# A change to a kernel

A Trainium2 kernel in raw Bass for eight cores. Each change is traced through the code before it is run; then its result is given, and at the end why.

## The inputs

The reference program's inputs, by name, type and shape, before any split over the cores:

~~~text
x: float32 [4, 2048, 512]
ctx_1024: float32 [4, 77, 512]
mask_BxSxS2_ik0: int32 [4, 2048, 77]
L0_xattn_Wq: float32 [512, 512]
L0_xattn_bq: float32 [512]
L0_xattn_Wk: float32 [512, 512]
L0_xattn_bk: float32 [512]
L0_xattn_Wv: float32 [512, 512]
L0_xattn_bv: float32 [512]
L0_xattn_Wo: float32 [512, 512]
L0_xattn_bo: float32 [512]
L0_ffn_w_fc: float32 [2048, 512]
L0_ffn_b_fc: float32 [2048]
L0_ffn_w_proj: float32 [512, 2048]
L0_ffn_b_proj: float32 [512]
~~~

## The kernel

This version passes the check below. Parts that the changes do not touch are left out, as marked.

~~~python
from contextlib import ExitStack
import concourse.bass as bass
import numpy as np
from concourse import mybir
ALU = mybir.AluOpType
ACT = mybir.ActivationFunctionType
AX = mybir.AxisListType
F32 = mybir.dt.float32
BF16 = mybir.dt.bfloat16
I16 = mybir.dt.int16
I32 = mybir.dt.int32
P = 128
E = 512
HID = 2048
B, S, S2 = 4, 2048, 77
CORES = 8
CORE_ROWS = B * S // CORES
TILES = 4
GROUPS = CORE_ROWS // (TILES * P)
ALL_TILES = GROUPS * TILES
KC = E // P
HC = HID // P
BLK = 32
PAD = BLK + 1
WIDE = HID
HALF = WIDE // 2
TURNS = HALF // P
W_RING = 3
HQT_RING = 4
HID_RING = 4
LN_EPS = 1e-5
M_BITS = 3
EXP_BITS = 0x7F800000
EXP_BITS_HI = 0x7F80
LEAST = 2.0 ** -126
MASKED = -3.0e38
CONSTS = (-0.5, LN_EPS, -1.0)
UNSCALE = 2.0 ** (-2 * M_BITS)
ATTN_SCALE = 1.0 / float(np.sqrt(np.float32(E)))
STREAM = (
    ("wfc", 0), ("wfc", 1), ("wfc", 2), ("wfc", 3), ("wp", 0), ("x", 0), ("x", 1), ("wp", 1), ("hid", 0),
    ("wp", 2), ("x", 2), ("hid", 1), ("wp", 3), ("x", 3), ("hid", 2), ("hid", 3), ("hid", 4),
    ("hid", 5), ("hid", 6), ("hid", 7),
)
STEP = {job: i for i, job in enumerate(STREAM)}
HALVES = [1 if kind == "x" else 2 for kind, _ in STREAM]
W_JOBS = [job for job in STREAM if job[0] in ("wfc", "wp")]
JOBS = [("k", m) for m in range(KC)] + [("key_bias", 0)] + [("keys", m) for m in range(KC)] + [("key_mean", 0)] + \
       [("xT0", t) for t in range(TILES)] + [("v", m) for m in range(KC)] + [("xT1", t) for t in range(TILES)]
JOB = {job: j for j, job in enumerate(JOBS)}
JOB_BANKS = 4
AT_ONCE = 4
LAST = 2
KEEP_WARM = (18, 6)
WARM = 24
def halves_before(i):
    return sum(HALVES[:i])
def parts_before(i):
    return i + max(0, i - (len(STREAM) - LAST))
def halves_through(job):
    return halves_before(STEP[job] + 1)
def need(eng, semaphore, count):
    if count > 0:
        eng.wait_ge(semaphore, count)
def spread(ap, n):
    p, b = ap.shape
    return ap.rearrange("p (b o) -> p b o", o=1).broadcast_to([p, b, n])
def xattn_ffn(nc, x, mask, ctxT, WkT, WqN, WvT, WoT, bq, bk, bv, bo, w_fc, b_fc, w_proj, b_proj, out):
    with ExitStack() as ctx:
        def sb(name, shape, dt):
            return ctx.enter_context(nc.sbuf_tensor(name, shape, dt))
        def ps(name, shape, dt):
            return ctx.enter_context(nc.psum_tensor(name, shape, dt))
        def sem(name):
            return ctx.enter_context(nc.semaphore(name))
        ident = sb("ident", [P, P], F32)
        identb = sb("identb", [P, P], BF16)
# ... lines 78 to 80 left out
        wfcT = sb("wfcT", [P, KC, HID], BF16)
        wpT = sb("wpT", [P, HC, E], BF16)
        bfc = sb("bfc", [P, HID], F32)
        bproj = sb("bproj", [P, E], F32)
        bo_rep = sb("bo_rep", [S2, E], F32)
        bk_col = sb("bk_col", [P, KC], F32)
        bv_col = sb("bv_col", [P, KC], F32)
# ... lines 88 to 96 left out
        xin = [sb(f"xin{g}", [P, TILES, E], F32) for g in range(GROUPS)]
# ... lines 98 to 103 left out
        sc = [sb(f"sc{g}", [P, TILES, S2], F32) for g in range(GROUPS)]
        nmax = sb("nmax", [P, ALL_TILES], F32)
        ssum = sb("ssum", [P, ALL_TILES], F32)
        rsum = sb("rsum", [P, ALL_TILES], F32)
        live = sb("live", [P, 3, ALL_TILES], F32)
        probsT = [sb(f"probsT{g}", [S2, TILES * P], F32) for g in range(GROUPS)]
        x1 = [sb(f"x1_{g}", [P, TILES, E], F32) for g in range(GROUPS)]
# ... lines 111 to 123 left out
        q_val = sb("q_val", [P, 2, WIDE], BF16)
        xqT = sb("xqT", [P, ALL_TILES, KC, P], BF16)
        hqT = sb("hqT", [P, HQT_RING, HC, P], BF16)
        proj_sb = sb("proj_sb", [P, 2, E], F32)
        xT = [hid[HID_RING - GROUPS + g].rearrange("p b j -> p (b j)")[:, 0:TILES * E]
              .rearrange("p (t c r) -> p t c r", t=TILES, c=KC) for g in range(GROUPS)]
        wk = xT[1].rearrange("p t c r -> p (t c r)").rearrange("p (c f) -> p c f", c=KC)
# ... lines 131 to 137 left out
        av_banks = (attn_ps, proj_ps)
        proj_banks = (proj_ps, attn_ps)
# ... lines 140 to 142 left out
        rows_in, bo_loaded, bias_in = sem("rows_in"), sem("bo_loaded"), sem("bias_in")
# ... lines 144 to 153 left out
        ln1_stats, ln1_mv, ln1_var, rstd1_ready = (sem(n) for n in ("ln1_stats", "ln1_mv", "ln1_var", "rstd1_ready"))
        sc_done, sc_scaled = sem("sc_done"), sem("sc_scaled")
        pt_done, probs_ready, av_done, av_out = (sem(n) for n in ("pt_done", "probs_ready", "av_done", "av_out"))
        sc_masked, sc_max, sc_ready, exp_done = (sem(n) for n in ("sc_masked", "sc_max", "sc_ready", "exp_done"))
        any_key, live_step, live_ready = sem("any_key"), sem("live_step"), sem("live_ready")
        sum_done, sum_live, rsum_ready = sem("sum_done"), sem("sum_live"), sem("rsum_ready")
        x1_done = sem("x1_done")
        ln2_stats, ln2_mv, ln2_var, ln2_rstd, ln2_ready = (
            sem(n) for n in ("ln2_stats", "ln2_mv", "ln2_var", "ln2_rstd", "ln2_ready"))
        xn_done, x1b_done = sem("xn_done"), sem("x1b_done")
        q_max, q_guard, q_scale, q_int, q_done = (sem(n) for n in ("q_max", "q_guard", "q_scale", "q_int", "q_done"))
        turned, turned_out = sem("turned"), sem("turned_out")
        seeded, fc_done, staged = sem("seeded"), sem("fc_done"), sem("staged")
        proj_done, proj_out, res_done, last_done = (sem(n) for n in ("proj_done", "proj_out", "res_done", "last_done"))
        stored = [sem(f"stored{i}") for i in range(2)]
        x_g = x.rearrange("(g p t) e -> g p t e", p=P, t=TILES)
        out_g = out.rearrange("(g p t) e -> g p t e", p=P, t=TILES)
# ... lines 171 to 173 left out
        def tile_of(T):
            return T // TILES, T % TILES
        block = ctx.enter_context(nc.Block())
        @block.sync
        def _(sp):
            def load_weights(n):
                kind, u = W_JOBS[n]
                if n >= W_RING:
                    sp.wait_ge(q_int, STEP[W_JOBS[n - W_RING]] + 1)
                slot = w_in[:, n % W_RING, :]
                if n < len(parts_loaded):
                    for r, semaphore in enumerate(parts_loaded[n]):
                        sp.dma_start(slot[:, r * E:(r + 1) * E], wfc_g[u][:, r, :]).then_inc(semaphore, 16)
                else:
                    source = (wfc_g if kind == "wfc" else wp_g)[u]
                    sp.dma_start(slot.rearrange("p (r k) -> p r k", k=E), source).then_inc(w_loaded[n % W_RING], 16)
            def load_rows(g):
                if g == 0:
                    sp.dma_start(xin[g][:, 0:2, :], x_g[g][:, 0:2, :]).then_inc(x_ahead, 16)
                    sp.dma_start(xin[g][:, 2:TILES, :], x_g[g][:, 2:TILES, :]).then_inc(x_loaded[g], 16)
                else:
                    sp.dma_start(xin[g][:, :, :], x_g[g]).then_inc(x_loaded[g], 16)
                sp.dma_start(mask_in[g][:, :], mask_g[g]).then_inc(mask_loaded[g], 16)
            load_weights(0)
            sp.dma_start(ctx_in[:, :, :], ctxT).then_inc(ctx_loaded, 16)
            sp.dma_start(wk, WkT).then_inc(wk_loaded, 16)
            for a, b in ((bk_col, bk), (bq_col, bq), (bv_col, bv)):
                sp.dma_start(a[:, :], b).then_inc(rows_in, 16)
            load_weights(1)
            sp.dma_start(wq, WqN).then_inc(wq_loaded, 16)
            load_rows(0)
            load_weights(2)
            sp.dma_start(bo_rep[:, :], bo.rearrange("(a n) -> a n", a=1).broadcast_to([S2, E])).then_inc(bo_loaded, 16)
            load_weights(3)
            sp.dma_start(wv, WvT).then_inc(wv_loaded, 16)
            sp.dma_start(wo, WoT).then_inc(wo_loaded, 16)
            load_rows(1)
            load_weights(4)
            sp.dma_start(bfc[:, :], b_fc.rearrange("(a n) -> a n", a=1).broadcast_to([P, HID])).then_inc(bias_in, 16)
            sp.dma_start(bproj[:, :], b_proj.rearrange("(a n) -> a n", a=1).broadcast_to([P, E])).then_inc(bias_in, 16)
            for n in range(5, len(W_JOBS)):
                load_weights(n)
            for T in range(ALL_TILES):
                g, t = tile_of(T)
                if T < ALL_TILES - 1:
                    sp.wait_ge(res_done, T + 1)
                else:
                    sp.wait_ge(last_done, 1)
                sp.dma_start(out_g[g][:, t, :], x1[g][:, t, :]).then_inc(stored[T % 2], 16)
            for s in stored:
                sp.wait_ge(s, 16 * (ALL_TILES // 2))
        @block.gpsimd
        def _(pool):
            def mask_bias(g):
                pool.wait_ge(mask_step, g + 1)
                pool.wait_ge(job_out, JOB["key_bias", 0] + 1)
                nc.gpsimd.tensor_tensor(
                    mask_add[g][:, :, :], mask_add[g][:, :, :],
                    key_bias[:, :].rearrange("p (o k) -> p o k", o=1).broadcast_to([P, TILES, S2]), ALU.add)\
                    .then_inc(mask_ready, 1)
# ... lines 234 to 239 left out
            def inverse_root1(g):
                r = slice(g * TILES, (g + 1) * TILES)
                pool.wait_ge(ln1_mv, (g + 1) * TILES)
                nc.gpsimd.tensor_tensor(var1[:, r], mv1[:, r, 1], consts[:, 1:2].broadcast_to([P, TILES]), ALU.add)\
                    .then_inc(ln1_var, 1)
                pool.wait_ge(ln1_var, g + 1)
                nc.gpsimd.tensor_tensor(rstd1[:, r], var1[:, r], consts[:, 0:1].broadcast_to([P, TILES]), ALU.pow)\
                    .then_inc(rstd1_ready, 1)
            def scores_masked(g):
                pool.wait_ge(sc_scaled, g + 1)
                pool.wait_ge(mask_ready, g + 1)
                nc.gpsimd.tensor_tensor(sc[g][:, :, :], sc[g][:, :, :], mask_add[g][:, :, :], ALU.add)\
                    .then_inc(sc_masked, 1)
            def scores_less_max(g):
                pool.wait_ge(sc_max, g + 1)
                nc.gpsimd.tensor_tensor(sc[g][:, :, :], sc[g][:, :, :],
                                        spread(nmax[:, g * TILES:(g + 1) * TILES], S2), ALU.add).then_inc(sc_ready, 1)
            def alive(g):
                r = slice(g * TILES, (g + 1) * TILES)
                pool.wait_ge(any_key, g + 1)
                nc.gpsimd.tensor_tensor(live[:, 1, r], live[:, 0, r], consts[:, 2:3].broadcast_to([P, TILES]), ALU.pow)\
                    .then_inc(live_step, 1)
                pool.wait_ge(live_step, g + 1)
                nc.gpsimd.tensor_tensor(live[:, 2, r], live[:, 1, r], live[:, 0, r], ALU.mult).then_inc(live_ready, 1)
            def residual(g, t):
                pool.wait_ge(av_out, g * TILES + t + 1)
                r = x1[g][:, t, :]
                nc.gpsimd.tensor_tensor(r, r, xin[g][:, t, :], ALU.add).then_inc(x1_done, 1)
            def inverse_root2(n):
                r = slice(2 * n, 2 * n + 2)
                pool.wait_ge(ln2_mv, 2 * n + 2)
                nc.gpsimd.tensor_tensor(var2[:, r], mv2[:, r, 1], consts[:, 1:2].broadcast_to([P, 2]), ALU.add)\
                    .then_inc(ln2_var, 1)
                nc.gpsimd.tensor_tensor(nmean2[:, r], mv2[:, r, 0], consts[:, 2:3].broadcast_to([P, 2]), ALU.mult)\
                    .then_inc(ln2_var, 1)
                pool.wait_ge(ln2_var, 2 * n + 2)
                nc.gpsimd.tensor_tensor(rstd2[:, r], var2[:, r], consts[:, 0:1].broadcast_to([P, 2]), ALU.pow)\
                    .then_inc(ln2_rstd, 1)
                pool.wait_ge(ln2_rstd, n + 1)
                nc.gpsimd.tensor_tensor(shift2[:, r], nmean2[:, r], rstd2[:, r], ALU.mult).then_inc(ln2_ready, 1)
            def add_bias(T):
                g, t = tile_of(T)
                pool.wait_ge(xn_done, T + 1)
                if T == 0:
                    pool.wait_ge(bias_in, 2 * 16)
                nc.gpsimd.tensor_tensor(x1[g][:, t, :], x1[g][:, t, :], bproj[:, :], ALU.add).then_inc(x1b_done, 1)
            def result(T):
                g, t = tile_of(T)
                pool.wait_ge(proj_out, T + 1)
                pool.wait_ge(x1b_done, T + 1)
                r = x1[g][:, t, :]
                nc.gpsimd.tensor_tensor(r, r, proj_sb[:, T % 2, :], ALU.add).then_inc(res_done, 1)
            nc.gpsimd.memset(ident[:, :], 0.0).then_inc(ident_step, 1)
            pool.wait_ge(ident_step, 1)
            nc.gpsimd.affine_select(out=ident[:, :], in_=ident[:, :], compare_op=ALU.not_equal, fill=1.0,
                                    base=0, pattern=[[-1, P]], channel_multiplier=1).then_inc(ident_ready, 1)
            nc.gpsimd.memset(minus_mean[:, :], -1.0 / E).then_inc(mean_ready, 1)
            pool.wait_ge(const_ready, 1)
            inverse_root1(0)
            centre_keys()
            mask_bias(0)
            scores_masked(0)
            scores_less_max(0)
            alive(0)
            mask_bias(1)
            inverse_root1(1)
            for t in range(TILES):
                residual(0, t)
            inverse_root2(0)
            scores_masked(1)
            inverse_root2(1)
            scores_less_max(1)
            alive(1)
            for t in range(TILES):
                residual(1, t)
            inverse_root2(2)
            inverse_root2(3)
            for T in range(TILES):
                add_bias(T)
            for T in range(ALL_TILES - 1):
                result(T)
                if T + TILES < ALL_TILES:
                    add_bias(T + TILES)
        @block.scalar
        def _(act):
            def job_away(kind, n):
                j = JOB[kind, n]
                act.wait_ge(job_done, j + 1)
                bank = job_banks[j % JOB_BANKS]
                keys = bank[:, 0:S2]
                if kind == "k":
                    o = nc.scalar.activation(kT[:, n, :], keys, ACT.Identity, bias=bk_col[:, n:n + 1])
                elif kind == "key_bias":
                    o = nc.scalar.activation(key_bias[:, :], keys, ACT.Copy, scale=ATTN_SCALE)
                elif kind == "keys":
                    o = nc.scalar.activation(keysT[:, n, :], keys, ACT.Copy, scale=ATTN_SCALE)
                elif kind == "key_mean":
                    o = nc.scalar.activation(key_mean[:, :], keys, ACT.Copy)
                elif kind == "v":
                    o = nc.scalar.activation(vT[:, n, :], keys, ACT.Identity, bias=bv_col[:, n:n + 1])
                else:
                    g = int(kind[-1])
                    o = nc.scalar.activation(xT[g][:, n, :, :].rearrange("p c r -> p (c r)"), bank, ACT.Copy)
                o.then_inc(job_out, 1)
# ... lines 344 to 365 left out
                        dst = hqT[:, n % HQT_RING, h * TURNS:(h + 1) * TURNS, :]
                        src = src[:, :].rearrange("p (c r) -> p c r", r=P)
                    nc.scalar.activation(dst, src, ACT.Copy).then_inc(turned_out, 1)
            def exps(g):
                act.wait_ge(sc_ready, g + 1)
                nc.scalar.activation(sc[g][:, :, :], sc[g][:, :, :], ACT.Exp).then_inc(exp_done, 1)
            def probs_out(g):
                act.wait_ge(pt_done, g + 1)
                nc.scalar.activation(probsT[g][:, :], proj_ps[0:S2, :], ACT.Copy).then_inc(probs_ready, 1)
            def attn_out(g, t):
                T = g * TILES + t
                if t == 0:
                    act.wait_ge(rsum_ready, g + 1)
                act.wait_ge(av_done, T + 1)
                nc.scalar.activation(x1[g][:, t, :], av_banks[t % 2][:, :], ACT.Identity, scale=rsum[:, T:T + 1])\
                    .then_inc(av_out, 1)
            def normalize(n):
                act.wait_ge(ln2_ready, n + 1)
                if n >= 2:
                    act.wait_ge(q_int, STEP["x", n - 2] + 1)
                for T in (2 * n, 2 * n + 1):
                    g, t = tile_of(T)
                    blocks = slice(T % 2 * (E // BLK), (T % 2 + 1) * (E // BLK))
                    nc.scalar.activation(xn[n % 2][:, blocks, 0:BLK],
                                         x1[g][:, t, :].rearrange("p (b j) -> p b j", j=BLK), ACT.Identity,
                                         bias=shift2[:, T:T + 1], scale=rstd2[:, T:T + 1]).then_inc(xn_done, 1)
            def seed(T, u):
                if T > 0:
                    act.wait_ge(staged, 2 * (T - 1) + u + 1)
                nc.scalar.activation(fc_ps[u][:, :], bfc[:, u * HALF:(u + 1) * HALF], ACT.Copy, scale=1.0 / UNSCALE)\
                    .then_inc(seeded, 1)
            def gelu(T, halves=range(2)):
                if 0 in halves and T >= HID_RING:
                    act.wait_ge(q_int, STEP["hid", T - HID_RING] + 1)
                elif 0 in halves and T >= HID_RING - GROUPS:
                    act.wait_ge(pads_ready, T - (HID_RING - GROUPS) + 1)
                blocks = HALF // BLK
                for u in halves:
                    act.wait_ge(fc_done, 2 * T + u + 1)
                    nc.scalar.activation(hid[T % HID_RING][:, u * blocks:(u + 1) * blocks, 0:BLK],
                                         fc_ps[u][:, :].rearrange("p (b j) -> p b j", j=BLK), ACT.Gelu, scale=UNSCALE)\
                        .then_inc(staged, 1)
                    if T + 1 < ALL_TILES:
                        seed(T + 1, u)
            def projected(T):
                act.wait_ge(proj_done, T + 1)
                need(act, res_done, T - 1)
                nc.scalar.activation(proj_sb[:, T % 2, :], proj_banks[T % 2][:, :], ACT.Copy, scale=UNSCALE).then_inc(proj_out, 1)
            act.wait_ge(const_ready, 1)
            nc.scalar.activation(table[:, :], consts[:, 0:1], ACT.Exp)
            act.wait_ge(rows_in, 3 * 16)
            for m in range(KC):
                job_away("k", m)
            turn_away(("wfc", 0))
# ... lines 420 to 432 left out
            probs_out(0)
            job_away("xT1", 2)
            job_away("xT1", 3)
            for t in range(TILES):
                attn_out(0, t)
            turn_away(("wfc", 3))
            normalize(0)
            normalize(1)
            exps(1)
            nc.scalar.activation(table[:, :], consts[:, 0:1], ACT.Gelu)
            turn_away(("wp", 0))
            act.wait_ge(bias_in, 2 * 16)
            act.wait_ge(primed, 1)
            seed(0, 0)
            turn_away(("x", 0))
            seed(0, 1)
            probs_out(1)
            gelu(0)
            turn_away(("x", 1))
            attn_out(1, 0)
            attn_out(1, 1)
            gelu(1)
            attn_out(1, 2)
            attn_out(1, 3)
            turn_away(("wp", 1))
            gelu(2, (0,))
            normalize(2)
# ... lines 460 to 483 left out
            projected(5)
            turn_away(("hid", 7))
            projected(6)
        @block.tensor
        def _(pe):
            def turn(job, half=None):
                i = STEP[job]
                pe.wait_ge(q_done, parts_before(i) + 1)
                for h in range(HALVES[i]) if half is None else (half,):
                    k = halves_before(i) + h
                    if h > 0 and i >= len(STREAM) - LAST:
                        pe.wait_ge(q_done, parts_before(i) + 2)
                    need(pe, turned_out, k - 1)
                    for j in range(TURNS):
                        col = h * HALF + j * P
                        mm = nc.tensor.transpose(turn_ps[k % 2][:, j * P:(j + 1) * P], q_val[:, i % 2, col:col + P],
                                                 identb[:, :])
                    mm.then_inc(turned, 1)
            def job(kind, n):
                j = JOB[kind, n]
                need(pe, job_out, j - JOB_BANKS + 1)
                bank = job_banks[j % JOB_BANKS]
                if kind in ("xT0", "xT1"):
                    g = int(kind[-1])
                    for c in range(KC):
                        mm = nc.tensor.transpose(bank[:, c * P:(c + 1) * P], xin[g][:, n, c * P:(c + 1) * P], ident[:, :])
                else:
                    for c in range(KC):
                        if kind == "k":
                            left, right = wk[:, c, n * P:(n + 1) * P], ctx_in[:, c, :]
                        elif kind == "key_bias":
                            left, right = bq_col[:, c:c + 1].broadcast_to([P, P]), kT[:, c, :]
                        elif kind == "keys":
                            left, right = wq[:, c, n * P:(n + 1) * P], kT[:, c, :]
                        elif kind == "key_mean":
                            left, right = minus_mean[:, :].broadcast_to([P, P]), keysT[:, c, :]
                        else:
                            left, right = wv[:, c, n * P:(n + 1) * P], ctx_in[:, c, :]
                        mm = nc.tensor.matmul(bank[:, 0:S2], left, right, start=(c == 0), stop=(c == KC - 1))
                mm.then_inc(job_done, 1)
# ... lines 524 to 537 left out
                                              start=(c == 0), stop=(c == KC - 1))
                mm.then_inc(sc_done, 1)
            def probs_turned(g):
                pe.wait_ge(exp_done, g + 1)
                if g == 0:
                    pe.wait_ge(vals_ready, 1)
                else:
                    pe.wait_ge(av_out, g * TILES)
                for t in range(TILES):
                    mm = nc.tensor.transpose(proj_ps[0:S2, t * P:(t + 1) * P], sc[g][:, t, :], ident[:, :])
                mm.then_inc(pt_done, 1)
            def attend(g, t):
                if t < 2:
                    pe.wait_ge(probs_ready, g + 1)
                else:
                    pe.wait_ge(av_out, g * TILES + t - 1)
                nc.tensor.matmul(av_banks[t % 2][:, :], probsT[g][:, t * P:(t + 1) * P], vals[:, :],
                                 start=True, stop=True).then_inc(av_done, 1)
            def warm(products):
                for _ in range(products):
                    nc.tensor.matmul(attn_ps[:, :], identb[:, :],
                                     identb[:, :].rearrange("p (o n) -> p o n", o=1).broadcast_to([P, E // P, P]),
                                     start=True, stop=True)
# ... lines 561 to 567 left out
            def fc(T, halves=range(2)):
                pe.wait_ge(turned_out, halves_through(("x", T // 2)))
                for u in halves:
                    pe.wait_ge(seeded, 2 * T + u + 1)
                    for j in range(HALF // E):
                        cols = slice(u * HALF + j * E, u * HALF + (j + 1) * E)
                        for c in range(KC):
                            mm = nc.tensor.matmul(fc_ps[u][:, j * E:(j + 1) * E], xqT[:, T, c, :], wfcT[:, c, cols],
                                                  start=False, stop=(c == KC - 1), skip_group_check=True)
                    mm.then_inc(fc_done, 1)
            def proj(T, quarters=range(HC // KC)):
                bank = proj_banks[T % 2]
                for u in quarters:
                    if u == 0 and T < 2:
                        pe.wait_ge(av_out, ALL_TILES)
                    elif u == 0:
                        pe.wait_ge(proj_out, T - 1)
                    if T < 2:
                        pe.wait_ge(turned_out, halves_through(("wp", u)))
                    pe.wait_ge(turned_out, halves_before(STEP["hid", T]) + u // 2 + 1)
                    for c in range(u * KC, (u + 1) * KC):
                        mm = nc.tensor.matmul(bank[:, :], hqT[:, T % HQT_RING, c, :], wpT[:, c, :],
                                              start=(c == 0), stop=(c == HC - 1))
                if HC // KC - 1 in quarters:
                    mm.then_inc(proj_done, 1)
            pe.wait_ge(const_ready, 1)
# ... lines 594 to 612 left out
            for t in range(TILES):
                job("xT0", t)
            scores(0)
            pe.wait_ge(wv_loaded, 16)
            for m in range(KC):
                job("v", m)
            turn(("wfc", 2))
# ... lines 620 to 623 left out
            probs_turned(0)
            job("xT1", 2)
            job("xT1", 3)
            attend(0, 0)
            attend(0, 1)
            turn(("wfc", 3))
            attend(0, 2)
# ... lines 631 to 633 left out
            turn(("wp", 0))
            pe.wait_ge(sc_scaled, GROUPS)
            warm(KEEP_WARM[0])
            turn(("x", 0))
            probs_turned(1)
            warm(KEEP_WARM[1])
            fc(0)
            turn(("x", 1))
            attend(1, 0)
            attend(1, 1)
            fc(1)
            attend(1, 2)
# ... lines 646 to 669 left out
            T = ALL_TILES - LAST - 1
# ... lines 671 to 680 left out
        def _(dve):
# ... lines 682 to 713 left out
            def block_scale(job):
                i, n = STEP[job], blocks_of(job)
                top = q_top[:, i % 2, 0:n]
                dve.wait_ge(q_max, i + 1)
                if job[0] in ("wfc", "wp"):
                    w = W_JOBS.index(job)
                    nc.vector.tensor_scalar(top, top, LEAST, None, ALU.max).then_inc(q_guard, 1)
                    dve.wait_ge(q_guard, w + 1)
                nc.vector.tensor_scalar(q_inv[:, i % 2, 0:n].bitcast(I32), top.bitcast(I32), EXP_BITS, EXP_BITS,
                                        ALU.bitwise_and, ALU.bitwise_xor).then_inc(q_scale, 1)
                upper = top.bitcast(I16).rearrange("p (b h) -> p b h", h=2)[:, :, 1:2]
                nc.vector.tensor_scalar(q_sc[:, i % 2, 0:n, :], upper.broadcast_to([P, n, 2]), EXP_BITS_HI, None,
                                        ALU.bitwise_and).then_inc(q_scale, 1)
            def block_int(job, half=None):
                kind, _ = job
                i, n = STEP[job], blocks_of(job)
                b = slice(0, n) if half is None else slice(half * n // 2, (half + 1) * n // 2)
                if kind in ("wfc", "wp"):
                    src = w_in[:, W_JOBS.index(job) % W_RING, :].rearrange("p (b j) -> p b j", j=BLK)
                else:
                    src = source(job)[:, b, 0:BLK]
                dve.wait_ge(q_scale, 2 * i + 1)
                nc.vector.scalar_tensor_tensor(
                    out=q_num[:, i % 2, b.start * BLK:b.stop * BLK].rearrange("p (b j) -> p b j", j=BLK), in0=src,
                    scalar=2.0 ** (M_BITS - 1), in1=spread(q_inv[:, i % 2, b], BLK), op0=ALU.mult, op1=ALU.mult)\
                    .then_inc(q_int, 1)
            def block_out(job, half=None):
                i, n = STEP[job], blocks_of(job)
                b = slice(0, n) if half is None else slice(half * n // 2, (half + 1) * n // 2)
                dve.wait_ge(q_int, parts_before(i) + 1 + (half or 0))
                dve.wait_ge(q_scale, 2 * i + 2)
                need(dve, turned, halves_before(i - 1) if i else 0)
                shape = "p (b j w) -> p b j w"
                pair = q_sc[:, i % 2, b, :].bitcast(BF16).rearrange("p b (o w) -> p b o w", o=1)\
                    .broadcast_to([P, b.stop - b.start, BLK // 2, 2])
                cols = slice(b.start * BLK, b.stop * BLK)
                nc.vector.tensor_tensor(q_val[:, i % 2, cols].rearrange(shape, j=BLK // 2, w=2),
                                        q_num[:, i % 2, cols].rearrange(shape, j=BLK // 2, w=2), pair, ALU.mult)\
                    .then_inc(q_done, 1)
# ... lines 753 to 756 left out
            def ln1_bn(g, tiles):
                for t in tiles:
                    dve.wait_ge(x_ahead if g == 0 and t < 2 else x_loaded[g], 16)
                    nc.vector.bn_stats(bn1[:, g * TILES + t, :], xin[g][:, t, :]).then_inc(ln1_stats, 1)
# ... lines 761 to 777 left out
                r = slice(g * TILES, (g + 1) * TILES)
                dve.wait_ge(sc_max, g + 1)
                nc.vector.tensor_scalar(live[:, 0, r], nmax[:, r], -0.5 * MASKED, None, ALU.is_le).then_inc(any_key, 1)
            def probs_sum(g):
                dve.wait_ge(exp_done, g + 1)
                nc.vector.tensor_reduce(ssum[:, g * TILES:(g + 1) * TILES], sc[g][:, :, :], AX.X, ALU.add)\
                    .then_inc(sum_done, 1)
            def probs_live(g):
                r = slice(g * TILES, (g + 1) * TILES)
                dve.wait_ge(sum_done, g + 1)
                dve.wait_ge(live_ready, g + 1)
                nc.vector.tensor_tensor(ssum[:, r], ssum[:, r], live[:, 2, r], ALU.mult).then_inc(sum_live, 1)
            def probs_rsum(g):
                r = slice(g * TILES, (g + 1) * TILES)
                dve.wait_ge(sum_live, g + 1)
                nc.vector.reciprocal(rsum[:, r], ssum[:, r]).then_inc(rsum_ready, 1)
            def values_out():
                dve.wait_ge(vals_done, 1)
                dve.wait_ge(bo_loaded, 16)
                nc.vector.tensor_tensor(vals[:, :], proj_ps[0:S2, :], bo_rep[:, :], ALU.add).then_inc(vals_ready, 1)
            def ln2(T):
                g, t = tile_of(T)
                dve.wait_ge(x1_done, T + 1)
                nc.vector.bn_stats(bn2[:, T, :], x1[g][:, t, :]).then_inc(ln2_stats, 1)
            def ln2_aggr(n):
                dve.wait_ge(ln2_stats, 2 * n + 2)
# ... lines 804 to 833 left out
            scores_live(0)
            block_out(("wfc", 3))
            ln1_bn(1, (0,))
            probs_sum(0)
            probs_live(0)
            probs_rsum(0)
            ln1_bn(1, (1, 2))
            values_out()
            ln1_bn(1, (3,))
            mask_term(1)
# ... lines 844 to 859 left out
            block_scale(("x", 0))
            block_int(("x", 0))
            block_out(("x", 0))
            probs_sum(1)
            block_max(("x", 1))
            probs_live(1)
            block_scale(("x", 1))
            probs_rsum(1)
            block_int(("x", 1))
            block_max(("wp", 1))
            block_out(("x", 1))
            block_scale(("wp", 1))
# ... lines 872 to 894 left out
                    for half in range(2):
                        block_int(STREAM[i], half)
                        block_out(STREAM[i], half)
            T = ALL_TILES - 1
            g, t = tile_of(T)
            dve.wait_ge(proj_done, ALL_TILES)
            dve.wait_ge(x1b_done, ALL_TILES)
            nc.vector.scalar_tensor_tensor(out=x1[g][:, t, :], in0=proj_banks[T % 2][:, :], scalar=UNSCALE, in1=x1[g][:, t, :],
                                           op0=ALU.mult, op1=ALU.add).then_inc(last_done, 1)
def kernel(x, ctx_1024, mask_BxSxS2_ik0, L0_xattn_Wq, L0_xattn_bq, L0_xattn_Wk, L0_xattn_bk, L0_xattn_Wv,
           L0_xattn_bv, L0_xattn_Wo, L0_xattn_bo, L0_ffn_w_fc, L0_ffn_b_fc, L0_ffn_w_proj, L0_ffn_b_proj):
    import concourse.bacc as bacc
# ... lines 907 to 937 left out
    laid = {name[3:]: nc.dram_tensor(name, a.shape, mybir.dt.from_np(a.dtype), kind="ExternalInput").ap()
            for name, a in in_maps[0].items()}
    out = nc.dram_tensor("out_0", (CORE_ROWS, E), F32, kind="ExternalOutput").ap()
# ... lines 941 to 944 left out
~~~

## The check

Each version is built for the chip and then run in the instruction-level simulator with its race detector on. The run must end, and the outputs must be finite and agree with the reference within bounds. A version can fail by a data race, a semaphore race, a deadlock, NaN or inf, wrong values, a read of memory that it has not written, or a refusal by the build. The simulator fills memory that was never written with NaN and refuses most reads of bytes that still belong to an earlier tile.

## Change 1, to the kernel above

~~~diff
--- before.py
+++ after.py
@@ -37,6 +37,8 @@
 CONSTS = (-0.5, LN_EPS, -1.0)
 UNSCALE = 2.0 ** (-2 * M_BITS)
 ATTN_SCALE = 1.0 / float(np.sqrt(np.float32(E)))
+PART_ROWS = (0, 64, 96)
+PART_SPAN = PART_ROWS[-1] + 1
 STREAM = (
     ("wfc", 0), ("wfc", 1), ("wfc", 2), ("wfc", 3), ("wp", 0), ("x", 0), ("x", 1), ("wp", 1), ("hid", 0),
     ("wp", 2), ("x", 2), ("hid", 1), ("wp", 3), ("x", 3), ("hid", 2), ("hid", 3), ("hid", 4),
@@ -81,7 +83,9 @@
         wfcT = sb("wfcT", [P, KC, HID], BF16)
         wpT = sb("wpT", [P, HC, E], BF16)
         bfc = sb("bfc", [P, HID], F32)
-        bproj = sb("bproj", [P, E], F32)
+        bproj_rest = sb("bproj_rest", [PART_SPAN, E], F32)
+        bproj_part = sb("bproj_part", [PART_SPAN, E], BF16)
+        unscale_rows = sb("unscale_rows", [PART_SPAN, P], BF16)
         bo_rep = sb("bo_rep", [S2, E], F32)
         bk_col = sb("bk_col", [P, KC], F32)
         bv_col = sb("bv_col", [P, KC], F32)
@@ -124,7 +128,6 @@
         q_val = sb("q_val", [P, 2, WIDE], BF16)
         xqT = sb("xqT", [P, ALL_TILES, KC, P], BF16)
         hqT = sb("hqT", [P, HQT_RING, HC, P], BF16)
-        proj_sb = sb("proj_sb", [P, 2, E], F32)
         xT = [hid[HID_RING - GROUPS + g].rearrange("p b j -> p (b j)")[:, 0:TILES * E]
               .rearrange("p (t c r) -> p t c r", t=TILES, c=KC) for g in range(GROUPS)]
         wk = xT[1].rearrange("p t c r -> p (t c r)").rearrange("p (c f) -> p c f", c=KC)
@@ -154,17 +157,19 @@
         ln1_stats, ln1_mv, ln1_var, rstd1_ready = (sem(n) for n in ("ln1_stats", "ln1_mv", "ln1_var", "rstd1_ready"))
         sc_done, sc_scaled = sem("sc_done"), sem("sc_scaled")
         pt_done, probs_ready, av_done, av_out = (sem(n) for n in ("pt_done", "probs_ready", "av_done", "av_out"))
-        sc_masked, sc_max, sc_ready, exp_done = (sem(n) for n in ("sc_masked", "sc_max", "sc_ready", "exp_done"))
+        sc_masked, sc_max, exp_done = (sem(n) for n in ("sc_masked", "sc_max", "exp_done"))
         any_key, live_step, live_ready = sem("any_key"), sem("live_step"), sem("live_ready")
-        sum_done, sum_live, rsum_ready = sem("sum_done"), sem("sum_live"), sem("rsum_ready")
-        x1_done = sem("x1_done")
+        sum_live, rsum_ready, probs_scaled = sem("sum_live"), sem("rsum_ready"), sem("probs_scaled")
+        rest_zeroed, rest_in, part_cut, rest_less = (
+            sem(n) for n in ("rest_zeroed", "rest_in", "part_cut", "rest_less"))
+        av_primed, av_seeded = [sem(f"av_primed{i}") for i in range(2)], sem("av_seeded")
         ln2_stats, ln2_mv, ln2_var, ln2_rstd, ln2_ready = (
             sem(n) for n in ("ln2_stats", "ln2_mv", "ln2_var", "ln2_rstd", "ln2_ready"))
-        xn_done, x1b_done = sem("xn_done"), sem("x1b_done")
+        xn_done = sem("xn_done")
         q_max, q_guard, q_scale, q_int, q_done = (sem(n) for n in ("q_max", "q_guard", "q_scale", "q_int", "q_done"))
         turned, turned_out = sem("turned"), sem("turned_out")
         seeded, fc_done, staged = sem("seeded"), sem("fc_done"), sem("staged")
-        proj_done, proj_out, res_done, last_done = (sem(n) for n in ("proj_done", "proj_out", "res_done", "last_done"))
+        proj_seeded, proj_done, proj_out = (sem(n) for n in ("proj_seeded", "proj_done", "proj_out"))
         stored = [sem(f"stored{i}") for i in range(2)]
         x_g = x.rearrange("(g p t) e -> g p t e", p=P, t=TILES)
         out_g = out.rearrange("(g p t) e -> g p t e", p=P, t=TILES)
@@ -210,15 +215,14 @@
             load_rows(1)
             load_weights(4)
             sp.dma_start(bfc[:, :], b_fc.rearrange("(a n) -> a n", a=1).broadcast_to([P, HID])).then_inc(bias_in, 16)
-            sp.dma_start(bproj[:, :], b_proj.rearrange("(a n) -> a n", a=1).broadcast_to([P, E])).then_inc(bias_in, 16)
+            sp.wait_ge(rest_zeroed, 1)
+            for r in PART_ROWS:
+                sp.dma_start(bproj_rest[r:r + 1, :], b_proj.rearrange("(a n) -> a n", a=1)).then_inc(rest_in, 16)
             for n in range(5, len(W_JOBS)):
                 load_weights(n)
             for T in range(ALL_TILES):
                 g, t = tile_of(T)
-                if T < ALL_TILES - 1:
-                    sp.wait_ge(res_done, T + 1)
-                else:
-                    sp.wait_ge(last_done, 1)
+                sp.wait_ge(proj_out, T + 1)
                 sp.dma_start(out_g[g][:, t, :], x1[g][:, t, :]).then_inc(stored[T % 2], 16)
             for s in stored:
                 sp.wait_ge(s, 16 * (ALL_TILES // 2))
@@ -250,10 +254,6 @@
                 pool.wait_ge(mask_ready, g + 1)
                 nc.gpsimd.tensor_tensor(sc[g][:, :, :], sc[g][:, :, :], mask_add[g][:, :, :], ALU.add)\
                     .then_inc(sc_masked, 1)
-            def scores_less_max(g):
-                pool.wait_ge(sc_max, g + 1)
-                nc.gpsimd.tensor_tensor(sc[g][:, :, :], sc[g][:, :, :],
-                                        spread(nmax[:, g * TILES:(g + 1) * TILES], S2), ALU.add).then_inc(sc_ready, 1)
             def alive(g):
                 r = slice(g * TILES, (g + 1) * TILES)
                 pool.wait_ge(any_key, g + 1)
@@ -261,10 +261,6 @@
                     .then_inc(live_step, 1)
                 pool.wait_ge(live_step, g + 1)
                 nc.gpsimd.tensor_tensor(live[:, 2, r], live[:, 1, r], live[:, 0, r], ALU.mult).then_inc(live_ready, 1)
-            def residual(g, t):
-                pool.wait_ge(av_out, g * TILES + t + 1)
-                r = x1[g][:, t, :]
-                nc.gpsimd.tensor_tensor(r, r, xin[g][:, t, :], ALU.add).then_inc(x1_done, 1)
             def inverse_root2(n):
                 r = slice(2 * n, 2 * n + 2)
                 pool.wait_ge(ln2_mv, 2 * n + 2)
@@ -277,49 +273,34 @@
                     .then_inc(ln2_rstd, 1)
                 pool.wait_ge(ln2_rstd, n + 1)
                 nc.gpsimd.tensor_tensor(shift2[:, r], nmean2[:, r], rstd2[:, r], ALU.mult).then_inc(ln2_ready, 1)
-            def add_bias(T):
-                g, t = tile_of(T)
-                pool.wait_ge(xn_done, T + 1)
-                if T == 0:
-                    pool.wait_ge(bias_in, 2 * 16)
-                nc.gpsimd.tensor_tensor(x1[g][:, t, :], x1[g][:, t, :], bproj[:, :], ALU.add).then_inc(x1b_done, 1)
-            def result(T):
-                g, t = tile_of(T)
-                pool.wait_ge(proj_out, T + 1)
-                pool.wait_ge(x1b_done, T + 1)
-                r = x1[g][:, t, :]
-                nc.gpsimd.tensor_tensor(r, r, proj_sb[:, T % 2, :], ALU.add).then_inc(res_done, 1)
+            def rest_of_bias(n):
+                pool.wait_ge(part_cut, n + 1)
+                r = slice(PART_ROWS[n + 1], PART_SPAN)
+                nc.gpsimd.tensor_tensor(bproj_rest[r, :], bproj_rest[r, :], bproj_part[r, :], ALU.subtract)\
+                    .then_inc(rest_less, 1)
             nc.gpsimd.memset(ident[:, :], 0.0).then_inc(ident_step, 1)
             pool.wait_ge(ident_step, 1)
             nc.gpsimd.affine_select(out=ident[:, :], in_=ident[:, :], compare_op=ALU.not_equal, fill=1.0,
                                     base=0, pattern=[[-1, P]], channel_multiplier=1).then_inc(ident_ready, 1)
             nc.gpsimd.memset(minus_mean[:, :], -1.0 / E).then_inc(mean_ready, 1)
+            nc.gpsimd.memset(bproj_rest[:, :], 0.0).then_inc(rest_zeroed, 1)
+            nc.gpsimd.memset(unscale_rows[:, :], 1.0 / UNSCALE).then_inc(rest_zeroed, 1)
             pool.wait_ge(const_ready, 1)
             inverse_root1(0)
             centre_keys()
             mask_bias(0)
             scores_masked(0)
-            scores_less_max(0)
             alive(0)
             mask_bias(1)
             inverse_root1(1)
-            for t in range(TILES):
-                residual(0, t)
+            rest_of_bias(0)
+            rest_of_bias(1)
             inverse_root2(0)
             scores_masked(1)
             inverse_root2(1)
-            scores_less_max(1)
             alive(1)
-            for t in range(TILES):
-                residual(1, t)
             inverse_root2(2)
             inverse_root2(3)
-            for T in range(TILES):
-                add_bias(T)
-            for T in range(ALL_TILES - 1):
-                result(T)
-                if T + TILES < ALL_TILES:
-                    add_bias(T + TILES)
         @block.scalar
         def _(act):
             def job_away(kind, n):
@@ -366,19 +347,45 @@
                         dst = hqT[:, n % HQT_RING, h * TURNS:(h + 1) * TURNS, :]
                         src = src[:, :].rearrange("p (c r) -> p c r", r=P)
                     nc.scalar.activation(dst, src, ACT.Copy).then_inc(turned_out, 1)
+            def cut_bias(n):
+                if n == 0:
+                    act.wait_ge(rest_in, len(PART_ROWS) * 16)
+                else:
+                    act.wait_ge(rest_less, n)
+                r = slice(PART_ROWS[n], PART_SPAN)
+                nc.scalar.activation(bproj_part[r, :], bproj_rest[r, :], ACT.Copy).then_inc(part_cut, 1)
             def exps(g):
-                act.wait_ge(sc_ready, g + 1)
-                nc.scalar.activation(sc[g][:, :, :], sc[g][:, :, :], ACT.Exp).then_inc(exp_done, 1)
+                act.wait_ge(sc_max, g + 1)
+                for t in range(TILES):
+                    T = g * TILES + t
+                    nc.scalar.activation(sc[g][:, t, :], sc[g][:, t, :], ACT.Exp, bias=nmax[:, T:T + 1],
+                                         accum_out=ssum[:, T:T + 1]).then_inc(exp_done, 1)
             def probs_out(g):
                 act.wait_ge(pt_done, g + 1)
                 nc.scalar.activation(probsT[g][:, :], proj_ps[0:S2, :], ACT.Copy).then_inc(probs_ready, 1)
+            def attn_seed(g, t):
+                if t < 2:
+                    act.wait_ge(av_primed[t], g + 1)
+                else:
+                    act.wait_ge(av_out, g * TILES + t - 1)
+                nc.scalar.activation(av_banks[t % 2][:, :], xin[g][:, t, :], ACT.Copy).then_inc(av_seeded, 1)
             def attn_out(g, t):
                 T = g * TILES + t
-                if t == 0:
-                    act.wait_ge(rsum_ready, g + 1)
                 act.wait_ge(av_done, T + 1)
-                nc.scalar.activation(x1[g][:, t, :], av_banks[t % 2][:, :], ACT.Identity, scale=rsum[:, T:T + 1])\
-                    .then_inc(av_out, 1)
+                nc.scalar.activation(x1[g][:, t, :], av_banks[t % 2][:, :], ACT.Copy).then_inc(av_out, 1)
+            def attn_tiles(g, pair):
+                for t in (2 * pair, 2 * pair + 1):
+                    attn_seed(g, t)
+                for t in (2 * pair, 2 * pair + 1):
+                    attn_out(g, t)
+            def proj_seed(T):
+                g, t = tile_of(T)
+                if T < 2:
+                    act.wait_ge(av_out, ALL_TILES)
+                else:
+                    act.wait_ge(proj_out, T - 1)
+                nc.scalar.activation(proj_banks[T % 2][:, :], x1[g][:, t, :], ACT.Copy, scale=1.0 / UNSCALE)\
+                    .then_inc(proj_seeded, 1)
             def normalize(n):
                 act.wait_ge(ln2_ready, n + 1)
                 if n >= 2:
@@ -408,9 +415,11 @@
                     if T + 1 < ALL_TILES:
                         seed(T + 1, u)
             def projected(T):
+                g, t = tile_of(T)
                 act.wait_ge(proj_done, T + 1)
-                need(act, res_done, T - 1)
-                nc.scalar.activation(proj_sb[:, T % 2, :], proj_banks[T % 2][:, :], ACT.Copy, scale=UNSCALE).then_inc(proj_out, 1)
+                nc.scalar.activation(x1[g][:, t, :], proj_banks[T % 2][:, :], ACT.Copy, scale=UNSCALE).then_inc(proj_out, 1)
+                if T + 2 < ALL_TILES:
+                    proj_seed(T + 2)
             act.wait_ge(const_ready, 1)
             nc.scalar.activation(table[:, :], consts[:, 0:1], ACT.Exp)
             act.wait_ge(rows_in, 3 * 16)
@@ -433,15 +442,18 @@
             probs_out(0)
             job_away("xT1", 2)
             job_away("xT1", 3)
-            for t in range(TILES):
-                attn_out(0, t)
+            attn_tiles(0, 0)
+            attn_tiles(0, 1)
             turn_away(("wfc", 3))
             normalize(0)
             normalize(1)
+            cut_bias(0)
+            cut_bias(1)
+            cut_bias(2)
             exps(1)
             nc.scalar.activation(table[:, :], consts[:, 0:1], ACT.Gelu)
             turn_away(("wp", 0))
-            act.wait_ge(bias_in, 2 * 16)
+            act.wait_ge(bias_in, 16)
             act.wait_ge(primed, 1)
             seed(0, 0)
             turn_away(("x", 0))
@@ -449,11 +461,11 @@
             probs_out(1)
             gelu(0)
             turn_away(("x", 1))
-            attn_out(1, 0)
-            attn_out(1, 1)
+            attn_tiles(1, 0)
             gelu(1)
-            attn_out(1, 2)
-            attn_out(1, 3)
+            attn_tiles(1, 1)
+            proj_seed(0)
+            proj_seed(1)
             turn_away(("wp", 1))
             gelu(2, (0,))
             normalize(2)
@@ -484,6 +496,7 @@
             projected(5)
             turn_away(("hid", 7))
             projected(6)
+            projected(7)
         @block.tensor
         def _(pe):
             def turn(job, half=None):
@@ -538,21 +551,28 @@
                                               start=(c == 0), stop=(c == KC - 1))
                 mm.then_inc(sc_done, 1)
             def probs_turned(g):
-                pe.wait_ge(exp_done, g + 1)
                 if g == 0:
                     pe.wait_ge(vals_ready, 1)
                 else:
                     pe.wait_ge(av_out, g * TILES)
+                pe.wait_ge(probs_scaled, g + 1)
                 for t in range(TILES):
                     mm = nc.tensor.transpose(proj_ps[0:S2, t * P:(t + 1) * P], sc[g][:, t, :], ident[:, :])
                 mm.then_inc(pt_done, 1)
+            def ready_bank(i, g):
+                if i == 0:
+                    pe.wait_ge(sc_scaled, g + 1)
+                else:
+                    pe.wait_ge(probs_ready, g + 1)
+                nc.tensor.matmul(av_banks[i][:, :], identb[:, :],
+                                 identb[:, :].rearrange("p (o n) -> p o n", o=1).broadcast_to([P, E // P, P]),
+                                 start=True, stop=True).then_inc(av_primed[i], 1)
             def attend(g, t):
                 if t < 2:
                     pe.wait_ge(probs_ready, g + 1)
-                else:
-                    pe.wait_ge(av_out, g * TILES + t - 1)
+                pe.wait_ge(av_seeded, g * TILES + t + 1)
                 nc.tensor.matmul(av_banks[t % 2][:, :], probsT[g][:, t * P:(t + 1) * P], vals[:, :],
-                                 start=True, stop=True).then_inc(av_done, 1)
+                                 start=False, stop=True, skip_group_check=True).then_inc(av_done, 1)
             def warm(products):
                 for _ in range(products):
                     nc.tensor.matmul(attn_ps[:, :], identb[:, :],
@@ -578,16 +598,19 @@
             def proj(T, quarters=range(HC // KC)):
                 bank = proj_banks[T % 2]
                 for u in quarters:
-                    if u == 0 and T < 2:
-                        pe.wait_ge(av_out, ALL_TILES)
-                    elif u == 0:
-                        pe.wait_ge(proj_out, T - 1)
+                    if u == 0:
+                        pe.wait_ge(proj_seeded, T + 1)
+                        if T == 0:
+                            pe.wait_ge(part_cut, len(PART_ROWS))
+                            pe.wait_ge(rest_zeroed, 2)
+                        nc.tensor.matmul(bank[:, :], unscale_rows[:, :], bproj_part[:, :], start=False, stop=False,
+                                         skip_group_check=True)
                     if T < 2:
                         pe.wait_ge(turned_out, halves_through(("wp", u)))
                     pe.wait_ge(turned_out, halves_before(STEP["hid", T]) + u // 2 + 1)
                     for c in range(u * KC, (u + 1) * KC):
                         mm = nc.tensor.matmul(bank[:, :], hqT[:, T % HQT_RING, c, :], wpT[:, c, :],
-                                              start=(c == 0), stop=(c == HC - 1))
+                                              start=False, stop=(c == HC - 1), skip_group_check=True)
                 if HC // KC - 1 in quarters:
                     mm.then_inc(proj_done, 1)
             pe.wait_ge(const_ready, 1)
@@ -613,6 +636,7 @@
             for t in range(TILES):
                 job("xT0", t)
             scores(0)
+            ready_bank(0, 0)
             pe.wait_ge(wv_loaded, 16)
             for m in range(KC):
                 job("v", m)
@@ -624,6 +648,7 @@
             probs_turned(0)
             job("xT1", 2)
             job("xT1", 3)
+            ready_bank(1, 0)
             attend(0, 0)
             attend(0, 1)
             turn(("wfc", 3))
@@ -634,11 +659,12 @@
             turn(("wp", 0))
             pe.wait_ge(sc_scaled, GROUPS)
             warm(KEEP_WARM[0])
+            ready_bank(0, 1)
             turn(("x", 0))
             probs_turned(1)
-            warm(KEEP_WARM[1])
             fc(0)
             turn(("x", 1))
+            ready_bank(1, 1)
             attend(1, 0)
             attend(1, 1)
             fc(1)
@@ -778,26 +804,26 @@
                 r = slice(g * TILES, (g + 1) * TILES)
                 dve.wait_ge(sc_max, g + 1)
                 nc.vector.tensor_scalar(live[:, 0, r], nmax[:, r], -0.5 * MASKED, None, ALU.is_le).then_inc(any_key, 1)
-            def probs_sum(g):
-                dve.wait_ge(exp_done, g + 1)
-                nc.vector.tensor_reduce(ssum[:, g * TILES:(g + 1) * TILES], sc[g][:, :, :], AX.X, ALU.add)\
-                    .then_inc(sum_done, 1)
             def probs_live(g):
                 r = slice(g * TILES, (g + 1) * TILES)
-                dve.wait_ge(sum_done, g + 1)
+                dve.wait_ge(exp_done, (g + 1) * TILES)
                 dve.wait_ge(live_ready, g + 1)
                 nc.vector.tensor_tensor(ssum[:, r], ssum[:, r], live[:, 2, r], ALU.mult).then_inc(sum_live, 1)
             def probs_rsum(g):
                 r = slice(g * TILES, (g + 1) * TILES)
                 dve.wait_ge(sum_live, g + 1)
                 nc.vector.reciprocal(rsum[:, r], ssum[:, r]).then_inc(rsum_ready, 1)
+            def probs_scale(g):
+                dve.wait_ge(rsum_ready, g + 1)
+                nc.vector.tensor_tensor(sc[g][:, :, :], sc[g][:, :, :],
+                                        spread(rsum[:, g * TILES:(g + 1) * TILES], S2), ALU.mult).then_inc(probs_scaled, 1)
             def values_out():
                 dve.wait_ge(vals_done, 1)
                 dve.wait_ge(bo_loaded, 16)
                 nc.vector.tensor_tensor(vals[:, :], proj_ps[0:S2, :], bo_rep[:, :], ALU.add).then_inc(vals_ready, 1)
             def ln2(T):
                 g, t = tile_of(T)
-                dve.wait_ge(x1_done, T + 1)
+                dve.wait_ge(av_out, T + 1)
                 nc.vector.bn_stats(bn2[:, T, :], x1[g][:, t, :]).then_inc(ln2_stats, 1)
             def ln2_aggr(n):
                 dve.wait_ge(ln2_stats, 2 * n + 2)
@@ -834,9 +860,9 @@
             scores_live(0)
             block_out(("wfc", 3))
             ln1_bn(1, (0,))
-            probs_sum(0)
             probs_live(0)
             probs_rsum(0)
+            probs_scale(0)
             ln1_bn(1, (1, 2))
             values_out()
             ln1_bn(1, (3,))
@@ -860,11 +886,11 @@
             block_scale(("x", 0))
             block_int(("x", 0))
             block_out(("x", 0))
-            probs_sum(1)
             block_max(("x", 1))
             probs_live(1)
             block_scale(("x", 1))
             probs_rsum(1)
+            probs_scale(1)
             block_int(("x", 1))
             block_max(("wp", 1))
             block_out(("x", 1))
@@ -895,12 +921,6 @@
                     for half in range(2):
                         block_int(STREAM[i], half)
                         block_out(STREAM[i], half)
-            T = ALL_TILES - 1
-            g, t = tile_of(T)
-            dve.wait_ge(proj_done, ALL_TILES)
-            dve.wait_ge(x1b_done, ALL_TILES)
-            nc.vector.scalar_tensor_tensor(out=x1[g][:, t, :], in0=proj_banks[T % 2][:, :], scalar=UNSCALE, in1=x1[g][:, t, :],
-                                           op0=ALU.mult, op1=ALU.add).then_inc(last_done, 1)
 def kernel(x, ctx_1024, mask_BxSxS2_ik0, L0_xattn_Wq, L0_xattn_bq, L0_xattn_Wk, L0_xattn_bk, L0_xattn_Wv,
            L0_xattn_bv, L0_xattn_Wo, L0_xattn_bo, L0_ffn_w_fc, L0_ffn_b_fc, L0_ffn_w_proj, L0_ffn_b_proj):
     import concourse.bacc as bacc
~~~

### Trace

1. The diff, hunk by hunk.
 - Constants: `PART_ROWS = (0, 64, 96)`, `PART_SPAN` = 97.
 - Buffers: `bproj` [128,512] F32 goes. `bproj_rest` [97,512] F32, `bproj_part` [97,512] BF16 and `unscale_rows` [97,128] BF16 arrive. `proj_sb` goes.
 - Semaphores: `sc_ready`, `sum_done`, `x1_done`, `x1b_done`, `res_done`, `last_done` go. `probs_scaled`, `rest_zeroed`, `rest_in`, `part_cut`, `rest_less`, `av_primed0/1`, `av_seeded`, `proj_seeded` arrive.
 - SP: three one-row bias loads behind `rest_zeroed`; output stores wait on `proj_out`.
 - Pool: `scores_less_max`, `residual`, `add_bias` and `result` go; `rest_of_bias` and two memsets arrive.
 - Act: `cut_bias`, `attn_seed`, `attn_tiles` and `proj_seed` arrive. `exps` runs per tile with bias and accumulator; `projected` writes `x1`; `projected(7)` is added.
 - PE: `ready_bank` arrives; `attend` and `proj` accumulate onto seeds; the bias enters as a matmul.
 - DVE: `probs_sum` and the final combine go; `probs_scale` arrives; `ln2` waits on `av_out`.

2. Space. Per partition, `bproj` (2048 bytes) and `proj_sb` (4096) go; `bproj_rest` (2048), `bproj_part` (1024) and `unscale_rows` (256) come. The total shrinks.

3. Bias split values. Pool zeroes all 97 rows of `bproj_rest`, then SP waits `rest_zeroed` 1 and loads rows 0, 64, 96. `cut_bias(0)` copies rows 0..96 to BF16, so every row of `bproj_part` is written before the matmul reads it. `rest_of_bias(0)` subtracts on rows 64..96 and `cut_bias(1)` rewrites those. `rest_of_bias(1)` subtracts on row 96 and `cut_bias(2)` rewrites it. The rows hold three successive parts, and the K=97 matmul with `1.0 / UNSCALE` = 64 sums them in the scale that `projected` undoes. The arithmetic is right if it runs.

4. Can `rest_zeroed` 1 be met by the wrong memset? Two Pool memsets increment it, `bproj_rest` first. The Trainium skill calls the GpSimdE queue strict FIFO, though it gives a Pool instruction's completion per core. Both increments come from one engine in queue order, and the wait for both counts uses 2. No fault is established here.

5. Order of the bias split across Pool and Act. Does each side reach its increment?
 Pool, after `inverse_root1(1)`: `rest_of_bias(0)`, `rest_of_bias(1)`, `inverse_root2(0)`, `scores_masked(1)`, `inverse_root2(1)`.
 `rest_of_bias(0)` opens with `pool.wait_ge(part_cut, n + 1)`, that is `part_cut` >= 1. The only increment of `part_cut` is in `cut_bias`, on Act.
 Act, in printed order: `attn_tiles(0, 0)`, `attn_tiles(0, 1)`, `turn_away(("wfc", 3))`, `normalize(0)`, `normalize(1)`, `cut_bias(0)`, `cut_bias(1)`, `cut_bias(2)`, `exps(1)`. No other call of `cut_bias` is added by the diff, and the old code had none.

6. What does `normalize(0)` need? `act.wait_ge(ln2_ready, n + 1)` is `ln2_ready` >= 1. `ln2_ready` is incremented on the last instruction of `inverse_root2(n)`, on Pool. The first call, `inverse_root2(0)`, stands after `rest_of_bias(1)` in Pool's program.
 With numbers: Pool stands at `part_cut` >= 1 with `part_cut` = 0. Act stands at `ln2_ready` >= 1 with `ln2_ready` = 0. Act reaches its first `part_cut` increment only after `normalize(0)` and `normalize(1)`, which need `ln2_ready` 1 and then 2. Pool reaches its first `ln2_ready` increment only after two `rest_of_bias` calls, which need `part_cut` 1 and then 2.
 Could a wait be passed over? Each engine has its own instruction stream, and a `wait_ge` on it stands in front of what follows. In the old version Pool's place here was taken by four `residual(0, t)` calls, which waited only on `av_out` 1..4. Act increments those in `attn_out(0, t)`, before `normalize(0)`, so that order closed. The new occupant waits on something behind `normalize`. The cycle is Pool -> `part_cut` -> Act -> `ln2_ready` -> Pool, and no timing releases it.

7. Does a third engine supply either count? The printed and changed lines on SP, PE and DVE wait on `part_cut` or feed `ln2_mv`, but increment neither `part_cut` nor `ln2_ready`. PE waits `part_cut` 3 in `proj(0)`, so it stops there at the latest. The finding stands.

8. Is anything certain met earlier? Attention of group 0: `ready_bank(0, 0)` waits `sc_scaled` 1 and writes `attn_ps` with `start=True`, whose first flag clears the bank's bits and then sets those of the 512 columns on all four quadrants. `attn_seed(0, 0)` waits `av_primed[0]` 1 and copies `xin` into the bank. `attend(0, 0)` waits `probs_ready` 1 and `av_seeded` 1, then accumulates with `start=False`. The Trainium skill says ScalarE writes leave the written-bits alone and a matmul without the first flag adds where they are set, so the seed is kept. Bank 1 is `proj_ps`: `ready_bank(1, 0)` waits `probs_ready` 1, after `probs_out(0)` has read it.
 For t = 2: `attn_seed` waits `av_out` 1 and `attend` waits `av_seeded` 3. `attn_tiles(0, 0)` issues seeds 0 and 1, then outs 0 and 1; PE supplies `av_done` 1 and 2 after those seeds. No cycle here.

9. The new softmax path. `exps(0)` waits `sc_max` 1; each tile uses `bias=nmax[:, T:T + 1]` and writes `ssum`. DVE's `probs_live(0)` waits `exp_done` 4 and `live_ready` 1. `live_ready` comes from `alive(0)`, which Pool issues before the stuck place. Then `sum_live`, `rsum_ready` and `probs_scaled` follow in order, and `probs_turned(0)` waits `probs_scaled` 1 after `vals_ready`. On DVE, `values_out` comes after `probs_scale(0)`. This section moves on to `normalize(0)`.

10. Legality of the split's operands. Starts 0, 64 and 96 with 97, 33 and 1 partitions stay within 128. The Pool subtract has two SBUF inputs from the same start partition, and GpSimd touches no PSUM. Nothing printed here calls for a refusal.

11. Later places, briefly. `proj_seed(0)` and `proj_seed(1)` wait `av_out` 8; `projected(T)` reads its bank, then `proj_seed(T + 2)` waits `proj_out` T + 1 and writes the same bank. The bits stay set from `ready_bank` and `attend`. The stores wait `proj_out` T + 1, incremented by the write of `x1`. These look ordered but lie behind the cycle.

12. Left-out lines: bodies such as `turn_away`, `scores` and `ln2_aggr` are partly unseen. The cycle needs none of them, since both waits, both increments and both call orders are printed.

13. Weighing. The cycle of steps 5 and 6 is certain on every schedule. Nothing found ahead of it on the printed lines is a race or a bad read. The forecast is a hang: Pool stays at `rest_of_bias(0)` and Act at `normalize(0)`.

Verdict before the run: it deadlocks (chance of passing: 2 in 100).

### Result

The version deadlocked.

~~~text
DeadlockException: Deadlock detected!
simulate(): machine quiescent with 29 timeline(s) still parked — deadlock:
  core 0 I-146: parked on SemWait { wait: SyncWait { sync_type: semaphore, id: 159, ant_name: Some("part_cut"), wait_mode: sem_ge_imm, wait_value: Some(1), wait_reg: None }, receive_overhead_ns: 35 }
  core 0 I-1577: parked on SemWait { wait: SyncWait { sync_type: semaphore, id: 148, ant_name: Some("sc_masked"), wait_mode: sem_ge_imm, wait_value: Some(2), wait_reg: None }, receive_overhead_ns: 7 }
[cut]
~~~

## Trying a fix

Steps 5 and 6 found this cycle. I-146, waiting for `part_cut` 1, is Pool's `rest_of_bias(0)`; I-1577, waiting for `sc_masked` 2, lacks `scores_masked(1)` queued behind it. The other timelines are cut. Pool must supply `ln2_ready` 2 before `rest_of_bias(0)`.

~~~diff
--- before.py
+++ after.py
@@ -294,9 +294,9 @@
             mask_bias(1)
             inverse_root1(1)
-            rest_of_bias(0)
-            rest_of_bias(1)
             inverse_root2(0)
             scores_masked(1)
             inverse_root2(1)
+            rest_of_bias(0)
+            rest_of_bias(1)
             alive(1)
             inverse_root2(2)
~~~

Pool now gives `ln2_ready` 1 and 2 first, so Act passes `normalize(1)` and reaches `cut_bias(0)`; `part_cut` and `rest_less` then alternate. `alive(1)` comes later, but `probs_live(1)` also needs `exp_done` 8, which stands behind the same `cut_bias` calls. No count or buffer changes. The remaining risk is a fault hidden behind the old hang, in the seeded banks or in left-out lines; the printed waits for both look closed, so a pass is likely. Chance of passing: 85 in 100.

The patched version failed with a data race.

~~~text
RaceCondition: Serialization hazard (Pool instruction with Q7 core 0 reading SBUF partitions 96-111 then Pool instruction with Q7 core 6 reading SBUF partitions 96-111): the earlier instruction is Pool instruction #31 and engine Pool is only synchronized with Pool instructions through #30 when the current instruction issues; two Q7 cores both reading, or both writing, the same 16 SBUF partitions at the same time can corrupt data and hang the Pool engine (seen on trn2 hardware). Make the Pool engine wait for the earlier instruction's completion before it issues the current one.
Earlier instruction:
I-165 :  PL TensorTensor wait:S[part_cut]>=2 out=[dt.float32@bproj_rest_set+49152:[[512, 1], [1, 512]]] in=[dt.float32@bproj_rest_set+49152:[[512, 1], [1, 512]], dt.bfloat16@bproj_part_set+49152:[[512, 1], [1, 512]]] op=AluOpType.subtract  update:S[rest_less]++1
Current instruction:
[cut]
~~~

### A second try, on top of the first

The first cause was right: the deadlock is gone, and a fault it hid shows. I-165 waits for `part_cut` 2, so it is `rest_of_bias(1)` on row 96. Cores count from the operand's start, so its core 0 reads partitions 96-111. The current instruction is cut from the message; next in program order is the first operation of `alive(1)`, whose `live` operands start at partition 0, so its core 6 reads the same partitions. Its wait for `any_key` 2 rests on `sc_max`, not on `rest_less`. The change's slice `slice(PART_ROWS[n + 1], PART_SPAN)` brought in the shifted start, and no Pool wait before that operation covers its last completion. Row 64's subtract is covered by `part_cut` 2. A Pool wait inside `rest_of_bias` closes both exits, whatever follows.

~~~diff
--- before.py
+++ after.py
@@ -279,4 +279,5 @@
                 nc.gpsimd.tensor_tensor(bproj_rest[r, :], bproj_rest[r, :], bproj_part[r, :], ALU.subtract)\
                     .then_inc(rest_less, 1)
+                pool.wait_ge(rest_less, n + 1)
             nc.gpsimd.memset(ident[:, :], 0.0).then_inc(ident_step, 1)
             pool.wait_ge(ident_step, 1)
~~~

Pool issues nothing after either subtract until `rest_less` reaches 1 or 2, which the subtract itself supplies, so no cycle arises. Entry is ordered too: `part_cut` 1 follows `normalize(1)`, hence `ln2_ready` 2 and Pool's preceding `shift2` product; `part_cut` 2 follows `rest_less` 1. `scores_masked(1)` before them is covered if the detector follows Pool's queue order there. Other risks are faults further on, at the seeded banks or the tail. Chance of passing: 87 in 100.

The patched version passed the check.

The run confirms that both faults are gone in the simulator; the patched version was not run on a chip. The patch cures them and keeps the change. Only the wait for `rest_less` 2 holds Pool where nothing held it before; the wait for `rest_less` 1 is redundant, since `part_cut` 2, for which Pool waits next, already implies it. The first try's "Pool must supply `ln2_ready` 2" is false: moving the `cut_bias` calls ahead of `normalize(0)` also breaks the cycle.

## Why change 1 failed

The deciding rule of the first fault comes from the code: each engine runs its own program in order, so two waits close a cycle when each stands before the increment that the other needs. Before the change, `residual(0, t)` stood in Pool's place and waited for counts that Act gives ahead of `normalize(0)`. A chip would hang likewise, since no timing supplies either count; the version was not run there.

The second fault has another rule. In a Pool compute instruction the Q7 cores are counted from the operand's start partition, and the Trainium skill's GPSIMD page says that consecutive Pool instructions are no barrier between cores. When the start moves, two cores can be on the same 16 partitions at once unless Pool waits for the earlier completion. Before the change the printed Pool operands all started at partition 0, so each core kept its own partitions.

The trace in hindsight. The forecast was right by the real cause, and steps 5 and 6 decided it. Step 7 has one false phrase, "lines on SP, PE and DVE wait on `part_cut` or feed `ln2_mv`": of the printed lines SP does neither. Its conclusion holds, since none increments `part_cut` or `ln2_ready`. Step 4 is also wrong that a Pool instruction's completion is given per core: the GPSIMD page calls the instruction complete only when all eight cores are done, and it is the start of the next instruction that each core makes on its own. That step's finding stands. Step 10 noted the starts 0, 64 and 96 but looked only at their legality; the order between Pool instructions with different starts was the second fault, hidden behind the hang. Steps 8 and 9 rested partly on left-out lines, among them those that increment `sc_scaled` and `sc_max`. The seeded banks and the bias matmul of steps 3, 8, 10 and 11 stay in the patched version, which passed in the simulator; that settles nothing about the chip.

To carry over. When a change puts a two-engine exchange into existing programs, list for each of its waits what the incrementing engine must pass before that increment, and check that none of it lies behind the wait itself. Where it also gives a Pool instruction a new start partition, look at the Pool instructions before and after it: where a different core serves the same 16 partitions and both instructions read them, or both write them, Pool needs an explicit drain or a wait for the earlier completion, directly or through a count that another engine gives only after it.
